# A change to a kernel

A Trainium2 kernel in raw Bass. Each change is traced through the code before it is run; then its result is given, and at the end why.

## The inputs

From the reference program:

~~~python
kernel_name = 'mk_vit_tower_postln_d1_tok_img768_r4_0e045a'
~~~

The reference program's inputs, by name, type and shape:

~~~text
x: float32 [64, 3, 224, 224]
L0_tok_W: float32 [192, 768]
L0_attn_log_slope: float32 [12]
L0_attn_Wq: float32 [192, 192]
L0_attn_Wk: float32 [192, 192]
L0_attn_Wv: float32 [192, 192]
L0_attn_Wo: float32 [192, 192]
L0_attn_Wg1: float32 [192, 16]
L0_attn_Wg2: float32 [16, 192]
L0_attn_ln_w: float32 [192]
L0_attn_ln_b: float32 [192]
L0_ffn_slots: float32 [64, 192]
L0_ffn_scale: float32 [64]
L0_ffn_fc1_weight: float32 [64, 192, 768]
L0_ffn_fc1_bias: float32 [64, 768]
L0_ffn_fc2_weight: float32 [64, 768, 192]
L0_ffn_fc2_bias: float32 [64, 192]
L0_ffn_norm_weight: float32 [192]
~~~

## The kernel

This version passes the check below. Parts that the changes do not touch are left out, as marked.

~~~python
from contextlib import ExitStack
import concourse.bass as bass
from concourse import mybir
F32 = mybir.dt.float32
F32R = mybir.dt.float32r
ALU = mybir.AluOpType
ACT = mybir.ActivationFunctionType
AX = mybir.AxisListType.X
NB, C_IN, IMG, PATCH = 64, 3, 224, 16
GRID = IMG // PATCH
TOK = GRID * GRID
T = TOK // 2
PT = 2 * TOK
NP = NB // 2
D = 192
KP = PATCH * PATCH * C_IN // 128
G = D // 2
H = 12
HD = D // H
HA = 8
HB = H - HA
DA, DB = HA * HD, HB * HD
COLS = PT + TOK
HX = HA + 2 * HB
RANK = 16
ZL, ZT = 32, 64
ZK = ZT + RANK
S = 64
F = 768
# ... lines 30 to 41 left out
PARTS = ((0, 2 * DEEP), (2 * DEEP, NP))
Y2 = 3
assert RING % Y2 == 0
BANK = 512
# ... lines 46 to 52 stand in the diff
    h2_dram = nc.dram_tensor("h2_dram", [NP, T, 4, D], F32, kind="Internal").ap()
    comb_dram = nc.dram_tensor("comb_dram", [NP, 128, TOK], F32, kind="Internal").ap()
    y2_dram = nc.dram_tensor("y2_dram", [S, 2, NP, D], F32, kind="Internal").ap()
    y2_rows = y2_dram.rearrange("(u s) a p d -> u (s a p) d", s=2)
    out_v = out.rearrange("b t d -> (b t) d").rearrange("(p x m) d -> p m x d", x=4, m=T)
    with ExitStack() as ctx:
        def sb(name, shape):
            return ctx.enter_context(nc.sbuf_tensor(name, shape, F32))
        def sb_r(name, shape):
            return ctx.enter_context(nc.sbuf_tensor(name, shape, F32R))
        def sem(name):
            return ctx.enter_context(nc.semaphore(name))
        ps = ctx.enter_context(nc.psum_tensor("ps", [128, 8, BANK], F32))
        yT0, yT1 = sb("yT0", [128, S, NB]), sb("yT1", [128, NU, NB])
        bias1, pick = sb_r("bias1", [128, F]), sb("pick", [128, S])
        pickb = sb_r("pickb", [128, 2, 3, NB])
        ident = sb("ident", [128, 128])
# ... lines 70 to 73 left out
        def placer(at):
            at = [at]
# ... lines 76 to 88 left out
        wqh, wql = place("wqh", [128, 2, D + RANK], F32R), place("wql", [128, 2, D + RANK], F32R)
        wkh, wkl = place("wkh", [128, 2, D], F32R), place("wkl", [128, 2, D], F32R)
        hT = place("hT", [128, 2, PT])
        hTh, hTl = place("hTh", [128, 2, PT], F32R), place("hTl", [128, 2, PT], F32R)
        kA, kB = place("kA", [128, PT]), place("kB", [128, TOK])
        qA, qB = place("qA", [128, 2, PT]), place("qB", [128, 2, TOK])
        zs, gw = place("zs", [ZK, PT], F32R), place("gw", [ZK, D], F32R)
        kts = place("kts", [T, 2 * D])
        wvh, wvl = place("wvh", [128, 2, D], F32R), place("wvl", [128, 2, D], F32R)
        qd = place("qd", [128, 3, T])
        state = place("state", [128, 3, 2 * HD])
        vpad = place("vpad", [T, 4, H * 32])
# ... lines 101 to 106 left out
        sl, slq = place("sl", [S, D]), place("slq", [S, D])
        bst = place("bst", [128, F])
        wvst, wo = place("wvst", [128, 2, D]), place("wo", [128, 2, D])
# ... lines 110 to 129 left out
        woh, wol = sb_r("woh", [128, 2, D]), sb_r("wol", [128, 2, D])
        hb = sb("hb", [T, 4, D])
        t2 = sb("t2", [T, 4, D])
        gn = sb("gn", [T, 4, D])
        h2 = sb("h2", [T, 4, D])
        xn = sb("xn", [T, 4, D])
        tokT = sb("tokT", [G, 2, PT])
        slT = sb("slT", [G, 2, S])
        mask, parity = sb("mask", [128, HA]), sb("parity", [128, 2])
# ... lines 139 to 143 left out
        slst = sb("slst", [S, 4])
        st1, mv1 = sb("st1", [T, 4, 6]), sb("mv1", [T, 4, 2])
        st2, mv2 = sb("st2", [T, 4, 6]), sb("mv2", [T, 4, 2])
        rstd1, ve1, ve2, ra = sb("rstd1", [T, 4]), sb("ve1", [T, 4]), sb("ve2", [T, 2, 4]), sb("ra", [T, 2, 4])
        rstd2, amp, mur = ra[:, 0], ra[:, 1], sb("mur", [T, 4])
        ss, nra, nrb, nrm, invn, cosc = (sb(n, [T, 4]) for n in ("ss", "nra", "nrb", "nrm", "invn", "cosc"))
        expo = sb("expo", [128, 4, 4])
        ve = sb("ve", [128, DEEP, 4])
        Es = sb("Es", [128, TOK])
        lneg, lsum, lrec = (sb(n, [128, 1]) for n in ("lneg", "lsum", "lrec"))
# ... lines 154 to 160 stand in the diff
        rstd3, nb3 = sb("rstd3", [T, DEEP, 4]), sb("nb3", [T, DEEP, 4])
        first_loaded, gst_zeroed = sem("first_loaded"), sem("gst_zeroed")
        loaded, ident_st, mask_st, dist_st = sem("loaded"), sem("ident_st"), sem("mask_st"), sem("dist_st")
        expo_st = sem("expo_st")
        zeroed, dec_exp, dec_rdy = sem("zeroed"), sem("dec_exp"), sem("dec_rdy")
        wo_halved, bias1_rdy, pick_sum = sem("wo_halved"), sem("bias1_rdy"), sem("pick_sum")
        sl_st, slT_mm, slT_sb = sem("sl_st"), sem("slT_mm"), sem("slT_sb")
# ... lines 168 to 174 stand in the diff
        w_split, tables = sem("w_split"), sem("tables")
        zh_rdy, zl_rdy = sem("zh_rdy"), sem("zl_rdy")
        g_mm, g_sb = sem("g_mm"), sem("g_sb")
        q_mm, q_sb = sem("q_mm"), sem("q_sb")
        v_mm, v_sb = sem("v_mm"), sem("v_sb")
        ht_mm, hb_sb = sem("ht_mm"), sem("hb_sb")
# ... lines 181 to 185 left out
        t1_rdy, t2_rdy = sem("t1_rdy"), sem("t2_rdy")
        mv2_rdy, ra_rdy = sem("mv2_rdy"), sem("ra_rdy")
        ve1_rdy, ve2_rdy, ve4_rdy, nrb_rdy = sem("ve1_rdy"), sem("ve2_rdy"), sem("ve4_rdy"), sem("nrb_rdy")
        mur_rdy = sem("mur_rdy")
        h2_rdy, gn_rdy, xn_rdy, ss_rdy = sem("h2_rdy"), sem("gn_rdy"), sem("xn_rdy"), sem("ss_rdy")
        nra_rdy, nrm_rdy, invn_rdy, cosc_rdy = (sem(n) for n in ("nra_rdy", "nrm_rdy", "invn_rdy", "cosc_rdy"))
        h2_stored = sem("h2_stored")
# ... lines 193 to 234 left out
        def at_start(w):
            return isinstance(w, int) and w == 0
        block = ctx.enter_context(nc.Block())
        @block.sync
        def _(sp):
# ... lines 240 to 254 left out
            def load_weights(u, n):
                sp.dma_start(w1v[n][:, :, :], fc1[u]).then_inc(w_loaded[n], 16)
                sp.dma_start(w2v[n][:, :, :, :], fc2[u]).then_inc(w_loaded[n], 16)
            def store_h2(j):
                sp.wait_ge(h2_rdy, 4 * j + 4)
                sp.dma_start(h2_dram[j], h2[:, :, :]).then_inc(h2_stored, 16)
            def store_comb(j):
                sp.wait_ge(cb_sb, j + 1)
                sp.dma_start(comb_dram[j], cst[:, :]).then_inc(comb_stored, 16)
            def load_x(i):
                sp.wait_ge(xl_rdy, KP * i)
                sp.dma_start(x_sb[:, :, :], xT[i]).then_inc(x_loaded, 16)
            load_x(1)
            def step(i, d):
                if d:
                    store_h2(i - 2)
                load_x(i + 2)
# ... lines 272 to 278 stand in the diff
            with sp.Fori(2, NP - 2) as i:
                step(i, True)
            store_h2(NP - 4)
            store_comb(NP - 4)
# ... lines 283 to 289 stand in the diff
            load_weights(2, 2)
            store_comb(NP - 3)
            sp.wait_ge(og_sb, 2 * NP)
            load_weights(3, 3)
            store_h2(NP - 2)
# ... lines 295 to 297 left out
            def load_comb(p, n):
                sp.dma_start(cbuf[:, n], comb_dram[p]).then_inc(cbuf_loaded[n], 16)
            def load_h2(p, n):
                sp.dma_start(h2r[:, n], h2_dram[p]).then_inc(h2r_loaded[n], 16)
            sp.wait_ge(h2_stored, 16 * NP)
            sp.wait_ge(comb_stored, 16 * NP)
# ... lines 304 to 314 left out
            def load_y2(u0, u1, p0, p1, there):
                for a in range(2):
                    rows = slice(64 * a + 2 * u0, 64 * a + 2 * u1)
# ... lines 318 to 337 left out
        def _(pool):
# ... lines 339 to 350 left out
            pool.affine_select(out=mask[:, :], in_=mask[:, :], compare_op=ALU.is_ge, fill=0.0, base=0,
                               pattern=[[-HD, HA]], channel_multiplier=1).then_inc(mask_st, 1)
            pool.wait_ge(mask_st, 2)
            pool.affine_select(out=mask[:, :], in_=mask[:, :], compare_op=ALU.is_ge, fill=0.0, base=HD - 1,
                               pattern=[[HD, HA]], channel_multiplier=-1).then_inc(mask_st, 1)
            pool.wait_ge(dist_st, 3)
            pool.tensor_scalar(dist[:, :], dist[:, :], 0.0, None, ALU.max).then_inc(dist_st, 1)
            def split_x(i, chunks):
                for k in chunks:
                    pool.wait_ge(xh_rdy, 2 * i + k // (KP // 2) + 1)
                    pool.tensor_tensor(xl[:, k], x_sb[:, k], xh[:, k].bitcast(F32), ALU.subtract)\
                        .then_inc(xl_rdy, 1)
            split_x(0, range(KP))
# ... lines 364 to 377 stand in the diff
                        .then_inc(hTl_rdy[0], 1)
                if c:
                    first_norm(i - 1, 0)
                if d:
# ... lines 382 to 387 stand in the diff
                    pool.tensor_tensor(qd[:, 0:2], qa[:, 0], qa[:, 1], ALU.add).then_inc(qs_rdy, 1)
                    pool.wait_ge(q_sb, 2 * i + 2)
                    pool.tensor_tensor(qd[:, 2], qB[:, 0, T:TOK], qB[:, 1, T:TOK], ALU.add).then_inc(qs_rdy, 1)
                    pool.wait_ge(qs_rdy, 2 * i + 1)
                    pool.tensor_tensor(qd[:, 0:2], qd[:, 0:2], qdec[:, 0].unsqueeze(1).to_broadcast([128, 2, T]),
                                       ALU.mult).then_inc(qd_rdy, 1)
# ... lines 394 to 402 stand in the diff
                    combine_weights(i - 2)
            def inverse_norms(j):
                pool.wait_ge(nrm_rdy, j + 1)
                pool.tensor_tensor(invn[:, :], nrm[:, :], expo[0:T, 0], ALU.pow).then_inc(invn_rdy, 1)
            def first_norm(j, x):
                c = slice(x, 4, 2)
                pool.wait_ge(mv1_rdy, 4 * j + 2 * x + 2)
                pool.tensor_tensor(ve1[:, c], mv1[:, c, 1], expo[0:T, 3, c], ALU.add).then_inc(ve1_rdy, 1)
                pool.wait_ge(ve1_rdy, 2 * j + x + 1)
                pool.tensor_tensor(rstd1[:, c], ve1[:, c], expo[0:T, 0, c], ALU.pow).then_inc(rstd1_rdy, 1)
            def token_scales(j):
                pool.wait_ge(mv2_rdy, 4 * j + 4)
                pool.tensor_tensor(ve2[:, 0], mv2[:, :, 1], expo[0:T, 3], ALU.add).then_inc(ve2_rdy, 1)
# ... lines 416 to 425 stand in the diff
                    pool.tensor_tensor(xn[0:T, t], gn[0:T, t], amp[:, t:t + 1].to_broadcast([T, D]), ALU.mult)\
                        .then_inc(xn_rdy, 1)
            def combine_weights(j):
                pool.wait_ge(crec_rdy, j + 1)
                pool.tensor_tensor(Cn[:, :, :], Ec[:, :, :], crec[:, :].unsqueeze(2).to_broadcast([T, 4, S]),
                                   ALU.mult).then_inc(Cn_rdy, 1)
            phase1(pool, step)
            pool.wait_ge(bias1_rdy, 2)
            pool.wait_ge(pick_sum, 1)
            def slot_step(u, n, v):
                if not (isinstance(u, int) and u < 2):
                    pool.wait_ge(fc1_mm, u - 1)
                src = pick[:, :].rearrange("p (u s) -> p u s", s=2)
# ... lines 439 to 465 left out
        def _(act):
# ... lines 467 to 471 left out
            act.activation(kdec[:, :], slope[:, :], ACT.Exp, scale=left[:, 0:1]).then_inc(tables, 1)
            for g in range(2):
                act.activation(qdec[:, g], steps[:, :], ACT.Exp, scale=rslope[:, g:g + 1]).then_inc(tables, 1)
# ... lines 475 to 478 left out
            def round_x(i, k):
                act.wait_ge(x_loaded, 16 * i + 16)
                c = slice(k * KP // 2, (k + 1) * KP // 2)
                act.activation(xh[:, c], x_sb[:, c], ACT.Copy).then_inc(xh_rdy, 1)
            for k in range(2):
                round_x(0, k)
            def step(i, a, c, d, d_before, more):
                if c:
# ... lines 487 to 524 stand in the diff
                    act.activation(gt[:, 0:PT], ps[:, 0, 0:PT], ACT.Tanh, scale=0.5).then_inc(g_sb, 1)
                    act.wait_ge(g_mm, 2 * i + 2)
                    for a in range(2):
# ... lines 528 to 550 stand in the diff
                    act.wait_ge(h2_stored, 16 * j)
# ... lines 552 to 562 stand in the diff
                               accum_out=lsum[:, 0:1]).then_inc(Es_rdy, 1)
                act.wait_ge(Lc_rdy, j + 1)
                act.activation(Ec[:, :, :], Lc[:, :, :], ACT.Exp).then_inc(Ec_rdy, 1)
            def dispatch(j, d_before):
                act.wait_ge(dt_mm, j + 1)
                act.activation(DT[:, :, :], ps[0:T, 0, 0:256].rearrange("p (c s) -> p c s", c=2),
                               ACT.Copy).then_inc(DT_sb, 1)
                act.wait_ge(lrec_rdy, j + 1)
                act.wait_ge(y_mm, j + 1)
                act.activation(ysb[:, :], ps[:, 1, 0:D], ACT.Identity, scale=lrec[:, 0:1]).then_inc(y_sb, 1)
# ... lines 573 to 575 left out
                act.activation(cst[:, :], ps[:, 4, 0:TOK], ACT.Copy).then_inc(cb_sb, 1)
# ... lines 577 to 604 left out
        def _(dve):
# ... lines 606 to 623 left out
            dve.tensor_tensor(wl[:, :, :], wst[:, :, 0:128], wh[:, :, :].bitcast(F32), ALU.subtract).then_inc(w_split, 1)
# ... lines 625 to 627 left out
            dve.tensor_copy(wqh[:, :, :], wqst[:, :, :]).then_inc(w_split, 1)
            dve.tensor_copy(wkh[:, :, :], wkst[:, :, :]).then_inc(w_split, 1)
            dve.tensor_copy(gw[:, :], gst[:, :]).then_inc(w_split, 1)
            dve.tensor_copy(wvh[:, :, :], wvst[:, :, :]).then_inc(w_split, 1)
            dve.wait_ge(w_split, 8)
            dve.tensor_tensor(wvl[:, :, :], wvst[:, :, :], wvh[:, :, :].bitcast(F32), ALU.subtract).then_inc(w_split, 1)
            dve.tensor_tensor(wql[:, :, :], wqst[:, :, :], wqh[:, :, :].bitcast(F32), ALU.subtract).then_inc(w_split, 1)
# ... lines 635 to 661 stand in the diff
                return ps[0:T, SC_AT + 2 * (t % 2) + t // 2, 0:D]
            def statistics(j, x):
# ... lines 664 to 677 left out
            def residual(j, x):
                dve.wait_ge(rstd1_rdy, 2 * j + x + 1)
                for a, t in enumerate(tiles(x)):
                    dve.wait_ge(t1_rdy, 4 * j + 2 * x + a + 1)
                    dve.scalar_tensor_tensor(t2[0:T, t], t2[0:T, t], rstd1[:, t:t + 1], hb[0:T, t],
                                             ALU.mult, ALU.add).then_inc(t2_rdy, 1)
# ... lines 684 to 690 left out
            def tokens(j):
                dve.wait_ge(mv2_rdy, 4 * j + 4)
# ... lines 693 to 698 stand in the diff
            def token_norms(j):
                dve.wait_ge(ss_rdy, 4 * j + 4)
                dve.wait_ge(ra_rdy, j + 1)
                dve.tensor_tensor(nra[:, :], ss[:, :], amp, ALU.mult).then_inc(nra_rdy, 1)
                dve.wait_ge(nra_rdy, j + 1)
# ... lines 704 to 713 stand in the diff
                dve.wait_ge(sc_mm, 3 * i + k + 1)
                src = ps[0:T, SC_AT:SC_AT + 4, 0:PT].rearrange("p r (c n) -> p r c n", c=2)
                dst = p_sb[:, k % 2].rearrange("p c (r n) -> p r c n", r=4)
# ... lines 717 to 720 left out
            def gated(i, g):
# ... lines 722 to 724 left out
                dve.scalar_tensor_tensor(og[:, c], gt[:, c], 1.0, ps[:, 6 + g, 0:(PT, TOK)[g]],
                                         ALU.add, ALU.mult).then_inc(og_sb, 1)
            def cosines(j):
                dve.wait_ge(lg_mm, j + 1)
                dve.wait_ge(cosc_rdy, j + 1)
                lg = ps[0:T, 6:8, LG_AT:LG_AT + 2 * S].rearrange("p x (t s) -> p x t s", s=S)
                dve.tensor_tensor(Lt[:, :, :].rearrange("p (t x) s -> p x t s", x=2), lg,
                                  cosc[:, :].rearrange("p (x t) -> p x t", x=2).unsqueeze(3)
                                  .to_broadcast([T, 2, 2, S]), ALU.mult).then_inc(Lt_rdy, 1)
                dve.wait_ge(Lt_rdy, j + 1)
                dve.reduce_max(cmx[:, :], Lt[:, :, :], AX).then_inc(cmx_rdy, 1)
                dve.wait_ge(cmx_rdy, j + 1)
                dve.tensor_tensor(Lc[:, :, :], Lt[:, :, :], cmx[:, :].unsqueeze(2).to_broadcast([T, 4, S]),
                                  ALU.subtract).then_inc(Lc_rdy, 1)
            def slot_maxima(j):
                dve.wait_ge(lt_mm, j + 1)
                dve.reduce_max(lneg[:, :], ps[:, 0, 0:TOK], AX, negate=True).then_inc(lneg_rdy, 1)
            def sums(j):
                dve.wait_ge(Es_rdy, j + 1)
                dve.reciprocal(lrec[:, :], lsum[:, :]).then_inc(lrec_rdy, 1)
                dve.wait_ge(Ec_rdy, j + 1)
                dve.reduce_sum(csum[:, :], Ec[:, :, :], AX).then_inc(csum_rdy, 1)
                dve.wait_ge(csum_rdy, j + 1)
# ... lines 748 to 761 stand in the diff
                    dve.tensor_tensor(hTl[:, 1], hT[:, 1], hTh[:, 1].bitcast(F32), ALU.subtract)\
                        .then_inc(hTl_rdy[1], 1)
# ... lines 764 to 773 stand in the diff
                    dve.wait_ge(ht_mm, i + 1)
                    dve.tensor_tensor(hb[:, :, :].rearrange("p (x t) d -> p x t d", x=2),
# ... lines 776 to 787 stand in the diff
                if a:
                    decay(i, 0)
                    dve.wait_ge(kt_mm, i + 1)
                    dve.tensor_tensor(kts[:, :].rearrange("p (h d) -> p h d", d=HD),
                                      ps[0:T, 6, 0:2 * D].rearrange("p (h d) -> p h d", d=HD),
                                      kdec[:, :].unsqueeze(2).to_broadcast([T, 2 * H, HD]),
                                      ALU.mult).then_inc(kts_rdy, 1)
# ... lines 795 to 798 left out
                    dve.tensor_tensor(state[:, :, :].rearrange("p x (q d) -> p x q d", d=HD),
                                      ps[:, 7, 0:6 * HD].rearrange("p (x q d) -> p x q d", q=2, d=HD),
                                      parity[:, :].unsqueeze(1).unsqueeze(3).to_broadcast([128, 3, 2, HD]),
                                      ALU.mult).then_inc(s_sb, 1)
                if d:
# ... lines 804 to 811 stand in the diff
                dve.wait_ge(tr_mm, u + 1)
                dve.tensor_copy(hgT[:, :, :].rearrange("p (x j) b -> p x (j b)", x=2), ps[:, 2:4, 0:FH])\
                    .then_inc(hgT_rdy, 1)
                if not (isinstance(u, int) and u < Y2):
# ... lines 816 to 836 left out
            def shift(p, n):
                dve.wait_ge(rstd3_rdy, p + 1)
                dve.scalar_tensor_tensor(nb3[:, n], mv3[:, n, :, 0], -1.0, rstd3[:, n],
                                         ALU.mult, ALU.mult).then_inc(nb3_rdy, 1)
# ... lines 841 to 843 left out
        def _(pe):
            pe.wait_ge(w_split, 4)
            pe.wait_ge(pick_sum, 1)
            def idle_products(bank, count):
                for _ in range(count):
                    pe.matmul(ps[:, bank, 0:128], ident[:, :], ident[:, :], start=True, stop=True)
            def product(out, hi, lo, x_hi, x_lo, start, stop):
# ... lines 851 to 872 stand in the diff
                pe.wait_ge(ident_st, 2)
                pe.wait_ge(sl_st, 5)
                for k in range(2):
                    mm = pe.transpose(ps[0:G, 5, k * S:(k + 1) * S], slq[:, k * G:(k + 1) * G], ident[0:S, 0:S])
# ... lines 877 to 882 stand in the diff
                for a in range(2):
                    n = slice((2 * a + x) * T, (2 * a + x + 1) * T)
                    product(ps[0:T, SC_AT + 2 * x + a, 0:D], ogh[:, n], ogl[:, n], woh[:, 0], wol[:, 0], True, False)
                n = slice(PT + x * T, PT + (x + 1) * T)
                for o, w in ((ogh, wol), (ogl, woh), (ogh, woh)):
                    for a in range(2):
                        rows = slice(DB * a, DB * a + DB)
# ... lines 890 to 892 left out
            def embed(i, g, c):
                if c:
                    pe.wait_ge(g_sb, 2 * i - 1 + g)
                for k in range(KP):
                    if g == 0:
                        pe.wait_ge(xl_rdy, KP * i + k + 1)
                        mm = product(ps[:, 0, 0:PT], wh[:, k], wl[:, k], xh[:, k], xl[:, k], k == 0, k == KP - 1)
                    else:
                        pe.matmul(ps[:, 1, 0:PT], whl[:, k], xl[:, k], start=(k == 0), stop=False)
                        mm = pe.matmul(ps[:, 1, 0:PT], whl[:, k], xh[:, k], start=False, stop=(k == KP - 1))
# ... lines 903 to 918 stand in the diff
                        rows = slice(32 * r, 32 * r + 32)
                        keys, queries = (kA, qA) if k < 2 else (kB, qB)
                        mm = pe.matmul(ps[0:T, SC_AT + r, mt * TOK:(mt + 1) * TOK].rearrange("p (b n) -> p b n", b=2),
                                       keys[rows, n], queries[rows, :, n], start=True, stop=True)
                mm.then_inc(sc_mm, 1)
            def keys_turned(i):
                pe.wait_ge(k_sb, 2 * i + 2)
                pe.wait_ge(hb_sb, i + 1)
                for a in range(2):
                    pe.transpose(ps[0:T, 6, a * DA:(a + 1) * DA], kA[:, a * TOK:a * TOK + T], ident[:, :])
                pe.transpose(ps[0:T, 6, 2 * DA:2 * D], kB[:, 0:T], ident[:, :]).then_inc(kt_mm, 1)
            def states(i):
                pe.wait_ge(kts_rdy, i + 1)
                pe.wait_ge(v_sb, 2 * i + 2)
# ... lines 933 to 941 left out
            def values(i, k):
# ... lines 943 to 949 left out
                for mt in range(2):
                    for odd in range(2):
                        for r in range(4):
                            a, h = (k, 2 * r + odd) if k < 2 else (r // 2, HA + 2 * (r % 2) + odd)
                            at = (a * TOK if k < 2 else 0) + mt * T
# ... lines 955 to 962 left out
            def carried(i, g):
                for x in ((0, 1), (2,))[g]:
                    for r in range(4):
                        rows, at = slice(32 * r, 32 * r + 32), (x * TOK if x < 2 else 0) + T
# ... lines 967 to 988 left out
            def logits(j):
                pe.wait_ge(tokT_sb, j + 1)
                for t in range(4):
                    at = LG_AT + S * (t % 2)
# ... lines 993 to 1006 left out
            def slot_inputs(j):
                pe.wait_ge(xn_rdy, 4 * j + 4)
                pe.wait_ge(DT_sb, j + 1)
                for k in range(2):
                    for a in range(2):
                        mm = pe.matmul(ps[64 * a:64 * a + 64, 1, 0:D], DT[:, k, 64 * a:64 * a + 64],
# ... lines 1013 to 1027 stand in the diff
                    embed(i, 0, c)
                if c:
                    if not a:
# ... lines 1031 to 1045 left out
                    logits(i - 2)
                if a:
                    h_turned(i, 1)
# ... lines 1049 to 1080 stand in the diff
                    if d:
                        pe.wait_ge(g_sb, 2 * i + 1)
                        logits_turned(i - 2)
# ... lines 1084 to 1103 left out
                    carried(i, 1)
                if d:
                    if c and not a:
# ... lines 1107 to 1112 stand in the diff
            def half_of(s, x):
                return s if x == 0 else 1 - s
            def fc2_pair(u, n):
                pe.wait_ge(hgT_rdy, u + 1)
                if not (isinstance(u, int) and u < 2):
                    pe.wait_ge(y2st_rdy, u - 1)
                for k in range(FJ):
                    for s in range(2):
                        at = 64 * half_of(s, k // 3)
# ... lines 1122 to 1124 left out
            def slot_step(u, n, v):
# ... lines 1126 to 1135 left out
                for x in range(2):
                    f = slice(x * FH, (x + 1) * FH)
                    for s in range(2):
                        at = 64 * half_of(s, x)
                        pe.matmul(ps[at:at + 64, x, 0:FH], y_u[:, u, s], w1v[n][:, s, f], start=False, stop=False)
                for x in range(2):
                    f = slice(x * FH, (x + 1) * FH)
                    for s in range(2):
                        at, half = 64 * half_of(s, x), slice(64 * s, 64 * s + 64)
# ... lines 1145 to 1173 left out
def kernel(**inputs):
# ... lines 1175 to 1179 left out
    def rows(w):
# ... lines 1181 to 1215 left out
~~~

## The check

Each version is built for the chip and then run in the instruction-level simulator with its race detector on. The run must end, and the outputs must be finite and agree with the reference within bounds. A version can fail by a data race, a semaphore race, a deadlock, NaN or inf, wrong values, a read of memory that it has not written, or a refusal by the build. The simulator fills memory that was never written with NaN and refuses most reads of bytes that still belong to an earlier tile.

## Change 1, to the kernel above

~~~diff
--- before.py
+++ after.py
@@ -46,7 +46,7 @@
 EPS = 1e-5
 assert 2 * DB == DA == 128
 SC_AT = 2
-V_AT = (2, 7)
+K_AT, Q_AT, V_AT = 2, 0, (4, 7)
 LG_AT = 2 * D
 def vit_tower(nc, xT, W, Wq, Wk, Wv, Wo, Wg1, Wg2, log_slope, row_slope, ln_w, ln_b, slots, scale, fc1, fc1b, fc2, fc2b,
               norm_w, out):
@@ -154,7 +154,7 @@
         DT = sb("DT", [T, 2, 128])
         Lt, Lc, Ec, Cn = (sb(n, [T, 4, S]) for n in ("Lt", "Lc", "Ec", "Cn"))
         cmx, csum, crec = (sb(n, [T, 4]) for n in ("cmx", "csum", "crec"))
-        ysb = sb("ysb", [128, D])
+        ysb, ysq = sb("ysb", [128, D]), sb("ysq", [T, 4, D])
         warm = sb("warm", [1, 2])
         cst = sb("cst", [128, TOK])
         st3, mv3 = sb("st3", [T, DEEP, 4, 6]), sb("mv3", [T, DEEP, 4, 2])
@@ -168,7 +168,7 @@
         x_loaded = sem("x_loaded")
         hT_mm, hT_sb = sem("hT_mm"), sem("hT_sb")
         xh_rdy, xl_rdy = sem("xh_rdy"), sem("xl_rdy")
-        hTh_rdy, hTl_rdy = sem("hTh_rdy"), [sem("hTl0_rdy"), sem("hTl1_rdy")]
+        hlo_sb, hx_rdy, hTh_rdy, hTl_rdy = sem("hlo_sb"), sem("hx_rdy"), sem("hTh_rdy"), [sem("hTl0_rdy"), sem("hTl1_rdy")]
         k_mm, k_sb = sem("k_mm"), sem("k_sb")
         qs_rdy, qd_rdy, parity_rdy = sem("qs_rdy"), sem("qd_rdy"), sem("parity_rdy")
         kt_mm, kts_rdy, s_mm, s_sb = sem("kt_mm"), sem("kts_rdy"), sem("s_mm"), sem("s_sb")
@@ -272,7 +272,7 @@
                 if d:
                     store_comb(i - 2)
             step(0, False)
-            sp.wait_ge(k_mm, 2)
+            sp.wait_ge(slT_sb, 1)
             for n in range(EARLY, RING):
                 load_weights(n, n)
             step(1, False)
@@ -283,7 +283,7 @@
             store_h2(NP - 3)
             sp.wait_ge(hT_mm, 2 * NP)
             load_weights(0, 0)
-            sp.wait_ge(k_mm, 2 * NP)
+            sp.wait_ge(q_mm, 2 * NP)
             load_weights(1, 1)
             sp.wait_ge(qd_rdy, 2 * NP)
             sp.wait_ge(sc_mm, 3 * NP)
@@ -364,14 +364,13 @@
             pool.wait_ge(dec_exp, HX)
             pool.affine_select(out=dec[:, :, :], in_=dec[:, :, :], compare_op=ALU.is_ge, fill=0.0, base=0,
                                pattern=[[0, HX], [1, T]], channel_multiplier=-1).then_inc(dec_rdy, 1)
-            pool.wait_ge(sl_st, 1)
             pool.wait_ge(expo_st, 4)
-            pool.tensor_tensor(slst[:, 1:2], slst[:, 0:1], expo[0:S, 1, 0:1], ALU.pow).then_inc(sl_st, 1)
-            pool.wait_ge(sl_st, 2)
-            pool.tensor_scalar(slst[:, 1:2], slst[:, 1:2], EPS, None, ALU.max).then_inc(sl_st, 1)
+            def slot_norms():
+                pool.wait_ge(sl_st, 1)
+                pool.tensor_tensor(slst[:, 1:2], slst[:, 0:1], expo[0:S, 1, 0:1], ALU.pow).then_inc(sl_st, 1)
+                pool.wait_ge(sl_st, 2)
+                pool.tensor_scalar(slst[:, 1:2], slst[:, 1:2], EPS, None, ALU.max).then_inc(sl_st, 1)
             def step(i, a, c, d, d_before, more):
-                if d:
-                    inverse_norms(i - 2)
                 if a:
                     pool.wait_ge(hTh_rdy, 2 * i + 1)
                     pool.tensor_tensor(hTl[:, 0], hT[:, 0], hTh[:, 0].bitcast(F32), ALU.subtract)\
@@ -382,6 +381,8 @@
                     scaled_tokens(i - 2)
                 if c:
                     first_norm(i - 1, 1)
+                if d:
+                    inverse_norms(i - 2)
                 if a:
                     pool.wait_ge(q_sb, 2 * i + 1)
                     qa = qA[:, :, :].rearrange("p b (a c m) -> p b a c m", a=2, c=2)[:, :, :, 1]
@@ -394,9 +395,9 @@
                     pool.wait_ge(qs_rdy, 2 * i + 2)
                     pool.tensor_tensor(qd[:, 2], qd[:, 2], qdec[:, 1], ALU.mult).then_inc(qd_rdy, 1)
                 if more:
-                    if c:
-                        pool.wait_ge(gn_rdy, 4 * i)
                     split_x(i + 1, range(KP))
+                if at_start(i):
+                    slot_norms()
                 if c:
                     token_scales(i - 1)
                 if d:
@@ -416,10 +417,13 @@
                 pool.tensor_scalar(ve2[:, 1], mv2[:, :, 1], 1.0 + EPS, EPS * EPS, ALU.mult, ALU.add)\
                     .then_inc(ve2_rdy, 1)
                 pool.wait_ge(ve2_rdy, 2 * j + 2)
+                if not (isinstance(j, int) and j == 0):
+                    pool.wait_ge(cosc_rdy, j)
                 pool.tensor_tensor(ra[:, :, :], ve2[:, :, :], expo[0:T, 0].unsqueeze(1).to_broadcast([T, 2, 4]),
                                    ALU.pow).then_inc(ra_rdy, 1)
             def scaled_tokens(j):
                 pool.wait_ge(ra_rdy, j + 1)
+                pool.wait_ge(gn_rdy, 4 * j + 4)
                 if not (isinstance(j, int) and j == 0):
                     pool.wait_ge(y_mm, j)
                 for t in range(4):
@@ -487,38 +491,55 @@
                     for g, n in enumerate((slice(0, PT), slice(PT, COLS))):
                         act.wait_ge(og_sb, 2 * i - 1 + g)
                         act.activation(ogh[:, n], og[:, n], ACT.Copy).then_inc(ogh_rdy, 1)
-                if d:
+                if d and a:
                     second_norm(i - 2)
                 if a:
-                    turned_h(i, 0)
+                    turned_h(i)
                 if d:
                     act.wait_ge(tokT_mm, i - 1)
                     act.activation(tokT[:, :, :], ps[0:G, 6:8, 0:PT], ACT.Copy).then_inc(tokT_sb, 1)
-                if a:
+                    if a or c:
+                        squares(i - 2)
+                    if not a:
+                        second_norm(i - 2)
+                if a:
+                    act.wait_ge(hT_mm, 2 * i + 2)
+                    act.activation(kA[0:64, :], ps[64:128, 1, 0:PT], ACT.Copy).then_inc(hlo_sb, 1)
+                    act.wait_ge(hx_rdy, 2 * i + 2)
+                    act.activation(hTh[:, 1], hT[:, 1], ACT.Copy).then_inc(hTh_rdy, 1)
                     use_table(ACT.Silu)
-                    turned_h(i, 1)
-                if more:
-                    for k in range(2):
-                        round_x(i + 1, k)
-                if a:
+                    if more:
+                        round_x(i + 1, 0)
+                    act.wait_ge(k_mm, 2 * i + 1)
+                    act.activation(kA[:, :], ps[:, K_AT, 0:PT], ACT.Silu).then_inc(k_sb, 1)
+                    act.wait_ge(k_mm, 2 * i + 2)
+                    for a in range(2):
+                        last = act.activation(kB[DB * a:DB * a + DB], ps[0:DB, K_AT + 1, a * TOK:(a + 1) * TOK],
+                                              ACT.Silu)
+                    last.then_inc(k_sb, 1)
                     act.wait_ge(q_mm, 2 * i + 1)
-                    act.activation(qA[:, 0], ps[:, 0, 0:PT], ACT.Silu, scale=parity[:, 0:1])
-                    act.activation(qA[:, 1], ps[:, 0, 0:PT], ACT.Silu, scale=parity[:, 1:2]).then_inc(q_sb, 1)
+                    act.activation(qA[:, 0], ps[:, Q_AT, 0:PT], ACT.Silu, scale=parity[:, 0:1])
+                    act.activation(qA[:, 1], ps[:, Q_AT, 0:PT], ACT.Silu, scale=parity[:, 1:2]).then_inc(q_sb, 1)
+                    act.wait_ge(v_mm, 2 * i + 1)
+                    act.activation(vpad[:, 0:2].rearrange("p t (j q d) -> p t j q d", q=4, d=HD)[:, :, :, 0:4:3, :],
+                                   ps[0:T, V_AT[0]:V_AT[0] + 2, 0:D].rearrange("p t (j q d) -> p t j q d", q=2, d=HD),
+                                   ACT.Silu).then_inc(v_sb, 1)
                     act.wait_ge(q_mm, 2 * i + 2)
                     for row in (0, ZT):
-                        act.activation(zs[row:row + RANK, :], ps[DB:DB + RANK, 1, 0:PT], ACT.Copy).then_inc(zh_rdy, 1)
+                        act.activation(zs[row:row + RANK, :], ps[DB:DB + RANK, Q_AT + 1, 0:PT], ACT.Copy)\
+                            .then_inc(zh_rdy, 1)
                     for a in range(2):
                         for b in range(2):
-                            last = act.activation(qB[DB * a:DB * a + DB, b], ps[0:DB, 1, a * TOK:(a + 1) * TOK],
+                            last = act.activation(qB[DB * a:DB * a + DB, b],
+                                                  ps[0:DB, Q_AT + 1, a * TOK:(a + 1) * TOK],
                                                   ACT.Silu, scale=parity[0:DB, b:b + 1])
                     last.then_inc(q_sb, 1)
-                    turned_v(i, 0)
-                    act.wait_ge(k_mm, 2 * i + 1)
-                    act.activation(kA[:, :], ps[:, 0, 0:PT], ACT.Silu).then_inc(k_sb, 1)
-                    act.wait_ge(k_mm, 2 * i + 2)
-                    for a in range(2):
-                        last = act.activation(kB[DB * a:DB * a + DB], ps[0:DB, 1, a * TOK:(a + 1) * TOK], ACT.Silu)
-                    last.then_inc(k_sb, 1)
+                    act.wait_ge(v_mm, 2 * i + 2)
+                    act.activation(vpad[:, 2:4].rearrange("p t (j q d) -> p (t j) q d", q=4, d=HD)[:, :, 0:4:3, :],
+                                   ps[0:T, V_AT[1], 0:2 * D].rearrange("p (j q d) -> p j q d", q=2, d=HD),
+                                   ACT.Silu).then_inc(v_sb, 1)
+                    if more:
+                        round_x(i + 1, 1)
                     if c:
                         act.wait_ge(og_sb, 2 * i)
                     act.wait_ge(g_mm, 2 * i + 1)
@@ -528,23 +549,16 @@
                         last = act.activation(gt[DB * a:DB * a + DB, PT:COLS], ps[0:DB, 1, a * TOK:(a + 1) * TOK],
                                               ACT.Tanh, scale=0.5)
                     last.then_inc(g_sb, 1)
-                    turned_v(i, 1)
-                if c:
-                    squares = h2 if a else hb
-                    if a and not (isinstance(i, int) and i == 1):
-                        act.wait_ge(h2_stored, 16 * (i - 1))
-                    for t in range(4):
-                        act.wait_ge(gn_rdy, 4 * (i - 1) + t + 1)
-                        act.activation(squares[0:T, t], gn[0:T, t], ACT.Square, accum_out=ss[:, t:t + 1]).then_inc(ss_rdy, 1)
+                elif c:
+                    squares(i - 1)
                 if d:
                     use_table(ACT.Exp)
                     exponentials(i - 2)
                     dispatch(i - 2, d_before)
-            def turned_v(i, a):
-                act.wait_ge(v_mm, 2 * i + a + 1)
-                dst = vpad[:, 2 * a:2 * a + 2].rearrange("p t (j q d) -> p (t j) q d", q=4, d=HD)
-                src = ps[0:T, V_AT[a], 0:2 * D].rearrange("p (j q d) -> p j q d", q=2, d=HD)
-                act.activation(dst[:, :, 0:4:3, :], src, ACT.Silu).then_inc(v_sb, 1)
+            def squares(j):
+                for t in range(4):
+                    act.wait_ge(gn_rdy, 4 * j + t + 1)
+                    act.activation(ysq[:, t], gn[0:T, t], ACT.Square, accum_out=ss[:, t:t + 1]).then_inc(ss_rdy, 1)
             def second_norm(j):
                 act.wait_ge(mur_rdy, j + 1)
                 if not (isinstance(j, int) and j == 0):
@@ -552,11 +566,11 @@
                 for t in range(4):
                     act.activation(h2[0:T, t], t2[0:T, t], ACT.Identity, scale=ra[:, 0, t:t + 1],
                                    bias=mur[:, t:t + 1]).then_inc(h2_rdy, 1)
-            def turned_h(i, k):
-                act.wait_ge(hT_mm, 2 * i + k + 1)
-                act.activation(hT[:, k], ps[:, k, 0:PT], ACT.Copy).then_inc(hT_sb, 1)
-                act.wait_ge(hT_sb, 2 * i + k + 1)
-                act.activation(hTh[:, k], hT[:, k], ACT.Copy).then_inc(hTh_rdy, 1)
+            def turned_h(i):
+                act.wait_ge(hT_mm, 2 * i + 1)
+                act.activation(hT[:, 0], ps[:, 0, 0:PT], ACT.Copy).then_inc(hT_sb, 1)
+                act.wait_ge(hT_sb, i + 1)
+                act.activation(hTh[:, 0], hT[:, 0], ACT.Copy).then_inc(hTh_rdy, 1)
             def exponentials(j):
                 act.wait_ge(lneg_rdy, j + 1)
                 act.activation(Es[:, :], ps[:, 0, 0:TOK], ACT.Exp, bias=lneg[:, 0:1],
@@ -635,27 +649,29 @@
             dve.tensor_tensor(wkl[:, :, :], wkst[:, :, :], wkh[:, :, :].bitcast(F32), ALU.subtract).then_inc(w_split, 1)
             low = slice(ZT, ZK)
             dve.tensor_tensor(gw[low, :], gst[low, :], gw[low, :].bitcast(F32), ALU.subtract).then_inc(w_split, 1)
-            dve.tensor_scalar(woh[:, :, :], wo[:, :, :], 0.5, None, ALU.mult).then_inc(wo_halved, 1)
-            dve.wait_ge(wo_halved, 1)
-            dve.scalar_tensor_tensor(wol[:, :, :], wo[:, :, :], 0.5, woh[:, :, :].bitcast(F32),
-                                     ALU.mult, ALU.subtract).then_inc(wo_halved, 1)
-            dve.tensor_tensor_reduce(out=slq[:, :], in0=sl[:, :], in1=sl[:, :], scale=1.0, scalar=0.0,
-                                     op0=ALU.mult, op1=ALU.add, accum_out=slst[:, 0:1]).then_inc(sl_st, 1)
-            dve.wait_ge(sl_st, 3)
-            dve.reciprocal(slst[:, 2:3], slst[:, 1:2]).then_inc(sl_st, 1)
-            dve.wait_ge(sl_st, 4)
-            dve.tensor_scalar(slq[:, :], sl[:, :], slst[:, 2:3], slst[:, 3:4], ALU.mult, ALU.mult)\
-                .then_inc(sl_st, 1)
-            dve.tensor_copy(bias1[:, :], bst[:, :]).then_inc(bias1_rdy, 1)
-            dve.wait_ge(bias1_rdy, 1)
-            dve.tensor_tensor(bias1[S:128, :], bst[S:128, :], bias1[S:128, :].bitcast(F32), ALU.subtract)\
-                .then_inc(bias1_rdy, 1)
-            dve.wait_ge(slT_mm, 1)
-            dve.tensor_copy(slT[:, :, :], ps[0:G, 5, 0:2 * S].rearrange("p (k s) -> p k s", k=2))\
-                .then_inc(slT_sb, 1)
             dve.wait_ge(parity_rdy, 2)
             dve.wait_ge(dec_rdy, 1)
             dve.wait_ge(tables, 3)
+            def output_weights():
+                dve.tensor_scalar(woh[:, :, :], wo[:, :, :], 0.5, None, ALU.mult).then_inc(wo_halved, 1)
+                dve.wait_ge(wo_halved, 1)
+                dve.scalar_tensor_tensor(wol[:, :, :], wo[:, :, :], 0.5, woh[:, :, :].bitcast(F32),
+                                         ALU.mult, ALU.subtract).then_inc(wo_halved, 1)
+            def slot_rows():
+                dve.tensor_tensor_reduce(out=slq[:, :], in0=sl[:, :], in1=sl[:, :], scale=1.0, scalar=0.0,
+                                         op0=ALU.mult, op1=ALU.add, accum_out=slst[:, 0:1]).then_inc(sl_st, 1)
+                dve.tensor_copy(bias1[:, :], bst[:, :]).then_inc(bias1_rdy, 1)
+                dve.wait_ge(bias1_rdy, 1)
+                dve.tensor_tensor(bias1[S:128, :], bst[S:128, :], bias1[S:128, :].bitcast(F32), ALU.subtract)\
+                    .then_inc(bias1_rdy, 1)
+                dve.wait_ge(sl_st, 3)
+                dve.reciprocal(slst[:, 2:3], slst[:, 1:2]).then_inc(sl_st, 1)
+                dve.wait_ge(sl_st, 4)
+                dve.tensor_scalar(slq[:, :], sl[:, :], slst[:, 2:3], slst[:, 3:4], ALU.mult, ALU.mult)\
+                    .then_inc(sl_st, 1)
+                dve.wait_ge(slT_mm, 1)
+                dve.tensor_copy(slT[:, :, :], ps[0:G, 5, 0:2 * S].rearrange("p (k s) -> p k s", k=2))\
+                    .then_inc(slT_sb, 1)
             def tiles(x):
                 return (x, 2 + x)
             def product_of(t):
@@ -693,6 +709,7 @@
                 if not (isinstance(j, int) and j == 0):
                     dve.wait_ge(xn_rdy, 4 * j)
                     dve.wait_ge(tokT_mm, j)
+                    dve.wait_ge(ss_rdy, 4 * j)
                 for t in range(4):
                     dve.scalar_tensor_tensor(gn[0:T, t], t2[0:T, t], mv2[:, t, 0:1], nw[:, :],
                                              ALU.subtract, ALU.mult).then_inc(gn_rdy, 1)
@@ -704,10 +721,17 @@
                 dve.tensor_tensor(nrb[:, :], nra[:, :], amp, ALU.mult).then_inc(nrb_rdy, 1)
                 dve.wait_ge(nrb_rdy, j + 1)
                 dve.tensor_scalar(nrm[:, :], nrb[:, :], EPS * EPS, None, ALU.max).then_inc(nrm_rdy, 1)
+            def mean_shifts(j):
+                dve.wait_ge(ra_rdy, j + 1)
                 dve.scalar_tensor_tensor(mur[:, :], mv2[:, :, 0], -1.0, rstd2, ALU.mult, ALU.mult).then_inc(mur_rdy, 1)
             def cosine_scales(j):
                 dve.wait_ge(invn_rdy, j + 1)
                 dve.tensor_tensor(cosc[:, :], amp, invn[:, :], ALU.mult).then_inc(cosc_rdy, 1)
+            def summed_h(i):
+                dve.wait_ge(hlo_sb, i + 1)
+                for x in range(2):
+                    dve.tensor_tensor(hT[64 * x:64 * x + 64, 1], ps[0:64, 1, 0:PT], kA[0:64, :],
+                                      ALU.add)                        .then_inc(hx_rdy, 1)
             def decay(i, k):
                 if k == 2:
                     dve.wait_ge(val_mm, 3 * i + 1)
@@ -748,14 +772,20 @@
                 dve.reciprocal(crec[:, :], csum[:, :]).then_inc(crec_rdy, 1)
             def step(i, a, c, d, d_before, more):
                 if d:
-                    token_norms(i - 2)
+                    mean_shifts(i - 2)
                 if c:
                     for g, n in enumerate((slice(0, PT), slice(PT, COLS))):
                         dve.wait_ge(ogh_rdy, 2 * i - 1 + g)
                         dve.tensor_tensor(ogl[:, n], og[:, n], ogh[:, n].bitcast(F32), ALU.subtract)\
                             .then_inc(ogl_rdy, 1)
+                if d and (a or c):
+                    tokens(i - 2)
+                if c:
                     first_norm(i - 1, 0)
                     residual(i - 1, 0)
+                if a:
+                    summed_h(i)
+                if c:
                     residual_statistics(i - 1, 0)
                 if a:
                     dve.wait_ge(hTh_rdy, 2 * i + 2)
@@ -764,10 +794,12 @@
                 if c:
                     first_norm(i - 1, 1)
                 if d:
-                    cosine_scales(i - 2)
+                    token_norms(i - 2)
                 if c:
                     residual(i - 1, 1)
                     residual_statistics(i - 1, 1)
+                if d:
+                    cosine_scales(i - 2)
                 if a:
                     if c:
                         dve.wait_ge(t2_rdy, 4 * i)
@@ -776,12 +808,13 @@
                                       ps[0:T, 6:8, 0:2 * D].rearrange("p x (t d) -> p x t d", t=2),
                                       lnb[:, :].unsqueeze(1).unsqueeze(1).to_broadcast([T, 2, 2, D]), ALU.add)\
                         .then_inc(hb_sb, 1)
-                    dve.wait_ge(q_sb, 2 * i + 2)
-                    dve.tensor_tensor(zs[ZL:ZL + RANK, :], ps[DB:DB + RANK, 1, 0:PT], zs[0:RANK, :].bitcast(F32),
+                if d:
+                    cosines(i - 2)
+                if a:
+                    dve.wait_ge(zh_rdy, 2 * i + 2)
+                    dve.tensor_tensor(zs[ZL:ZL + RANK, :], ps[DB:DB + RANK, Q_AT + 1, 0:PT], zs[0:RANK, :].bitcast(F32),
                                       ALU.subtract).then_inc(zl_rdy, 1)
-                if d:
-                    cosines(i - 2)
-                if c:
+                if c and not a:
                     tokens(i - 1)
                 if d and not a:
                     slot_maxima(i - 2)
@@ -804,8 +837,12 @@
                     sums(i - 2)
                 if a:
                     decay(i, 2)
+                    if at_start(i):
+                        output_weights()
                     gated(i, 0)
                     gated(i, 1)
+                    if at_start(i):
+                        slot_rows()
             phase1(dve, step)
             def slot_step(u, n, v):
                 m = n % Y2
@@ -851,22 +888,47 @@
                 pe.matmul(out, hi, x_lo, start=start, stop=False)
                 pe.matmul(out, lo, x_hi, start=False, stop=False)
                 return pe.matmul(out, hi, x_hi, start=False, stop=stop)
-            def project(i, g, hi, lo, done, more=0):
-                m = slice(0, DA) if g == 0 else slice(DA, D + more)
-                for k in range(2):
-                    pe.wait_ge(hTl_rdy[k], i + 1)
-                    mm = product(ps[0:m.stop - m.start, g, 0:PT], hi[:, k, m], lo[:, k, m], hTh[:, k], hTl[:, k],
-                                 k == 0, k == 1)
-                mm.then_inc(done, 1)
+            def project(i, bank, hi, lo, done, more=0):
+                groups = (slice(0, DA), slice(DA, D + more))
+                pe.wait_ge(hTl_rdy[0], i + 1)
+                for g, m in enumerate(groups):
+                    product(ps[0:m.stop - m.start, bank + g, 0:PT], hi[:, 0, m], lo[:, 0, m], hTh[:, 0], hTl[:, 0],
+                            True, False)
+                pe.wait_ge(hTl_rdy[1], i + 1)
+                for w, h in ((hi, hTl), (lo, hTh), (hi, hTh)):
+                    for g, m in enumerate(groups):
+                        rows = slice(64 * g, 64 * g + 64)
+                        mm = pe.matmul(ps[0:m.stop - m.start, bank + g, 0:PT], w[rows, 1, m], h[rows, 1],
+                                       start=False, stop=(w is hi and h is hTh))
+                        if w is hi and h is hTh:
+                            mm.then_inc(done, 1)
             def rows_of_v(i, a):
-                for t in (2 * a, 2 * a + 1):
-                    for k in range(2):
-                        n = slice(t * T, (t + 1) * T)
-                        mm = product(ps[0:T, V_AT[a], (t % 2) * D:(t % 2) * D + D],
-                                     hTh[:, k, n], hTl[:, k, n], wvh[:, k], wvl[:, k], k == 0, k == 1)
+                def at(mt):
+                    return ps[0:T, V_AT[0] + mt, 0:D] if a == 0 else ps[0:T, V_AT[1], mt * D:(mt + 1) * D]
+                def whole(mt):
+                    n = slice((2 * a + mt) * T, (2 * a + mt + 1) * T)
+                    product(at(mt), hTh[:, 0, n], hTl[:, 0, n], wvh[:, 0], wvl[:, 0], True, False)
+                def half(mt, h, w):
+                    x, n = mt if a == 0 else 0, (2 * a + mt) * T
+                    rows = slice(64 * x, 64 * x + 64)
+                    return pe.matmul(at(mt), h[rows, 1, n:n + T], w[rows, 1],
+                                     start=False, stop=(h is hTh and w is wvh))
+                pairs = ((hTh, wvl), (hTl, wvh), (hTh, wvh))
+                if a == 0:
+                    for mt in range(2):
+                        whole(mt)
+                    for h, w in pairs:
+                        for mt in range(2):
+                            mm = half(mt, h, w)
+                else:
+                    for mt in range(2):
+                        whole(mt)
+                        for h, w in pairs:
+                            mm = half(mt, h, w)
                 mm.then_inc(v_mm, 1)
             def gate(i):
-                pe.wait_ge(k_sb, 2 * i + 2)
+                pe.wait_ge(q_sb, 2 * i + 2)
+                pe.wait_ge(zl_rdy, i + 1)
                 pe.matmul(ps[:, 0, 0:PT], gw[:, 0:DA], zs[:, :], start=True, stop=True).then_inc(g_mm, 1)
                 pe.matmul(ps[0:DB, 1, 0:PT], gw[:, DA:D], zs[:, :], start=True, stop=True).then_inc(g_mm, 1)
             def slots_turned():
@@ -877,6 +939,8 @@
                 mm.then_inc(slT_mm, 1)
             def project_out(j, x, d_before):
                 pe.wait_ge(ogl_rdy, 2 * j + 2)
+                if at_start(j):
+                    pe.wait_ge((wo_halved, slT_sb)[x], 2 - x)
                 if x == 1 and d_before:
                     pe.wait_ge(cb_sb, j - 1)
                     pe.wait_ge(yT_sb, 2 * j - 2)
@@ -903,16 +967,11 @@
                 mm.then_inc(hT_mm, 1)
             def scores(i, k, c):
                 if k == 0:
-                    pe.wait_ge(k_sb, 2 * i + 1)
+                    pe.wait_ge(k_sb, 2 * i + 2)
+                    pe.wait_ge(q_sb, 2 * i + 1)
                     pe.wait_ge(v_sb, 2 * i + 1)
-                    if c:
-                        pe.wait_ge(t1_rdy, 4 * i)
-                    if at_start(i):
-                        pe.wait_ge(slT_sb, 1)
                 else:
                     pe.wait_ge(p_rdy, 3 * i + k)
-                    if k == 2:
-                        pe.wait_ge(k_sb, 2 * i + 2)
                 for mt in range(2):
                     n = slice(k * TOK + mt * T, k * TOK + mt * T + T) if k < 2 else slice(mt * T, mt * T + T)
                     for r in range(4):
@@ -1013,15 +1072,18 @@
                                        xn[0:T, 2 * a + k], start=(k == 0), stop=(k == 1))
                 mm.then_inc(y_mm, 1)
             def h_turned(i, k):
-                pe.wait_ge(hT_sb, 2 * i + k + 1)
-                for t in range(4):
-                    at = (t % 2) * D
-                    if k == 0:
-                        mm = pe.transpose(ps[0:T, 6 + t // 2, at:at + 128], hT[:, 0, t * T:(t + 1) * T], ident[:, :])
-                    else:
-                        mm = pe.matmul(ps[0:T, 6 + t // 2, at + 128:at + D], hT[:, 1, t * T:(t + 1) * T], pick[:, :],
-                                       start=True, stop=True)
-                if k == 1:
+                if k == 0:
+                    pe.wait_ge(hT_sb, i + 1)
+                    for t in range(4):
+                        at = (t % 2) * D
+                        pe.transpose(ps[0:T, 6 + t // 2, at:at + 128], hT[:, 0, t * T:(t + 1) * T], ident[:, :])
+                else:
+                    pe.wait_ge(hx_rdy, 2 * i + 2)
+                    for mt in range(2):
+                        for a in range(2):
+                            rows, at, n = slice(64 * a, 64 * a + 64), mt * D + 128, (2 * a + mt) * T
+                            mm = pe.matmul(ps[0:T, 6 + a, at:at + 64], hT[rows, 1, n:n + T],
+                                           ident[rows, rows], start=True, stop=True)
                     mm.then_inc(ht_mm, 1)
             def step(i, a, c, d, d_before, more):
                 if a:
@@ -1049,32 +1111,26 @@
                     if at_start(i):
                         pe.wait_ge(loaded, 16 * N_LOADS)
                         pe.wait_ge(w_split, 12)
-                        pe.wait_ge(wo_halved, 2)
-                        slots_turned()
-                    project(i, 0, wqh, wql, q_mm)
-                    project(i, 1, wqh, wql, q_mm, more=RANK)
                     if c:
                         pe.wait_ge(t1_rdy, 4 * i - 2)
+                    project(i, K_AT, wkh, wkl, k_mm)
+                    project(i, Q_AT, wqh, wql, q_mm, more=RANK)
+                    if c:
+                        pe.wait_ge(t1_rdy, 4 * i)
                     rows_of_v(i, 0)
                 if d and not a:
                     idle_products(1, 12 if c else 2)
                     logits_turned(i - 2)
                 if a:
-                    pe.wait_ge(q_sb, 2 * i + 1)
-                    project(i, 0, wkh, wkl, k_mm)
+                    pe.wait_ge(hb_sb, i + 1)
                     if d:
-                        pe.wait_ge(hb_sb, i + 1)
                         logits(i - 2)
-                    pe.wait_ge(q_sb, 2 * i + 2)
-                    pe.wait_ge(zl_rdy, i + 1)
-                    project(i, 1, wkh, wkl, k_mm)
                     scores(i, 0, c)
-                    gate(i)
-                    pe.wait_ge(hb_sb, i + 1)
                     if d:
                         pe.wait_ge(Lt_rdy, i - 1)
                     rows_of_v(i, 1)
                     keys_turned(i)
+                    gate(i)
                     scores(i, 1, c)
                     values(i, 0)
                     states(i)
@@ -1107,6 +1163,8 @@
                         pe.wait_ge(t1_rdy, 4 * i)
                     combine_turned(i - 2)
                     slot_inputs_turned(i - 2)
+                if at_start(i):
+                    slots_turned()
             phase1(pe, step)
             pe.wait_ge(cb_sb, NP)
             pe.wait_ge(yT_sb, 2 * NP)
~~~

### Trace

1. Hunks in order:
- Constants: `K_AT, Q_AT, V_AT = 2, 0, (4, 7)`. K goes to banks 2,3, Q to 0,1, first V pair to 4,5, second to 7.
- New `ysq` [T,4,192], 3072 bytes a partition; new semaphores `hlo_sb`, `hx_rdy`.
- SP: late weight loads wait `slT_sb` 1; `load_weights(1,1)` waits `q_mm`.
- Pool: `slot_norms` moves into step 0; `inverse_norms` moves later; a `gn_rdy` wait leaves `split_x`; waits on `cosc_rdy` and `gn_rdy` appear.
- ACT: new order K, Q, V; low half of h copied into `kA[0:64]`; squares go to `ysq`; `second_norm` and `turned_h` change.
- DVE: slot and output-weight setup moves to the end of step 0; `mean_shifts`, `summed_h`, `tokens(i-2)` and `cosines` are rearranged; `zs` waits `zh_rdy`.
- PE: 64-row halves in `project`, `rows_of_v`, `h_turned`; `gate` and `slots_turned` move.

2. Does the half-row arithmetic hold? Bank 1 holds wh·x in rows 0-63 and wl·x in rows 64-127. The old code contracted all 128 rows of `hT[:,1]`, so rows 64-127 of the weights had to repeat rows 0-63. `summed_h` writes the sum into both halves, and each group contracts one half: `rows = slice(64 * g, 64 * g + 64)`. Equal result. In `h_turned`, t = 2a+mt, so n = t·T, bank 6+a, column mt·192+128: the old placement. `ident[rows, rows]` is an identity for both a.

3. Row tiles and PSUM bits. The Trainium skill's PSUM page warns that different row tiles may not write one bank together. `project` sends rows 0-63 to bank+0 and rows 64-127 to bank+1. `rows_of_v(a=0)` uses banks 4 and 5; `h_turned` uses 6 and 7. For a=1, x is 0 for both halves, all in bank 7, and each group finishes before the next `start=True`, so cleared bits hurt nothing. That explains the two loop shapes.

4. `kA[0:64]` as scratch. ACT writes it after `hT_mm` 2i+2. Earlier PE reads of kA (scores, keys_turned of i-1) precede embed(i,1); the tensor-engine page says matmuls complete in program order. DVE waits `hlo_sb` i+1, one increment a trip. ACT waits `hx_rdy` 2i+2 before both `hTh[:,1]` and the SiLU write of kA. DVE has one PSUM and one SBUF input, both at partition 0; legal. Bank 1 is then overwritten by Q, issued after K, which waits `hTl_rdy[1]`, behind `summed_h`.

5. `hT[:,1]` overwritten at i: the ACT reader of i-1 is covered by DVE's `hTh_rdy` wait; PE readers by `hT_mm` through `hlo_sb`; DVE's own read by `hTl_rdy[1]`, which PE waits for ahead of that `hT_mm`.

6. Banks 2-5. K into 2,3 waits `t1_rdy` 4i-2, which covers x=0 (banks 2,3). V into 4,5 waits `t1_rdy` 4i. Scores overwrite 2-5 after `k_sb` 2i+2, `v_sb` 2i+1 and `q_sb` 2i+1. The dropped `t1_rdy` in scores is now earlier in the same PE stream.

7. Bank 1 between ACT and DVE: after `zh_rdy` 2i+2 DVE reads partitions 64-79 while ACT may read 0-63 for qB. Is that a collision? Quadrant 2 against quadrants 0 and 1; the PSUM page measures different quadrants of one bank as clean, and both are reads. `gate` waits `q_sb` 2i+2 and `zl_rdy` i+1 before writing banks 0,1.

8. Banks 6,7: PE waits `hb_sb` i+1, logits write columns 384 on, `Lt_rdy` i-1 precedes V in bank 7 and keys in bank 6. ACT's V read precedes `states`, which waits `v_sb` 2i+2.

9. Setup moved to step 0. `sl_st` runs: DVE 1, Pool 2,3, DVE 4,5. Pool reaches `slot_norms` after `split_x(1)`, which needs `round_x(1,1)`, behind `v_mm` 2; PE reaches that without slot data. PE waits `sl_st` 5 only at the end of step 0. Bank 5 then: DVE's decay(0,2) precedes that increment. `project_out(0,0)` waits `wo_halved` 2, `project_out(0,1)` (banks 4,5) waits `slT_sb` 1. SP's late ring loads wait `slT_sb` 1, behind every staging read by DVE and slots_turned. SP issued load_x(2) before that wait, so step 1 has its x. The staging addresses are left out.

10. Middle trip, i=5. DVE: mean_shifts(3), ogl, tokens(3), first_norm(4,0), residual(4,0), summed_h(5). Pool: hTl, first_norm(4,0), scaled_tokens(3) with `gn_rdy` 16, then first_norm(4,1), inverse_norms(3). ACT: ogh, second_norm(3), turned_h, tokT, squares(3), low half. `summed_h` needs ACT past tokT, hence PE past token_features(3), hence gn(3), whose tokens(3) comes earlier on DVE. No cycle. token_norms(3) has `ss_rdy` 16; inverse norms then feed cosine_scales(3). cosines(3) needs logits, which PE issues before waiting for `zl_rdy`.

11. Overwrites in the token chain: gn is guarded by `xn_rdy`, `tokT_mm` and `ss_rdy` 4j. ss of j is rewritten after gn of j, behind token_norms(j-1) on DVE. `amp` is guarded by `cosc_rdy` j; `ra[:,0]` and t2 against second_norm rest on a wait in the omitted lines of DVE's first_norm, where old code needed it too. tokens(i-2) reads t2 before first_norm(i-1) rewrites it, and mv2 before residual_statistics(i-1) rewrites it.

12. Last trips. i=NP: squares(NP-2), second_norm(NP-2), then `elif c` squares(NP-1); DVE does tokens(NP-2), later tokens(NP-1). The latter waits `ss_rdy` 4(NP-1), supplied by squares(NP-2). i=NP+1: no squares, and token_norms finds 4·NP. Could second_norm behind tokT at NP block DVE? Pool first_norm(NP-1,0) needs only mv1; a t2 write waiting on `h2_rdy` after the statistics leaves Pool and PE moving. The exact position is not printed. The rebinding `for a in range(2)` leaves a=1, inside the taken branch only.

13. Dropped `gn_rdy` in split_x: xl overwrites are held by `xh_rdy`, which ACT raises after `hT_mm` 2i+2, so embed(i) is over. `q_mm` 2·NP is behind all K products in PE order, so it frees the same weights.

14. Operand shape: the new V activation is written with free dims 2,6,2,16 on both sides. Two semaphores and 3 KiB are small growth.

15. No printed line gives a fault. The riskiest access is the ACT copy into `kA[0:64]` with DVE's read-back; `act.wait_ge(hx_rdy, 2 * i + 2)` and `dve.wait_ge(hlo_sb, i + 1)` close it. Remaining doubt lies in omitted aliasing and the t2 guard at step NP. The forecast is a pass.

Verdict before the run: it passes the check (chance of passing: 77 in 100).

### Result

The version passed the check. It also gave the right result on a Trainium2 chip.

## Why change 1 passed

A near version failed with a data race:

~~~text
RaceCondition: Single-core race (core 0)
WRITE(ra) without proper synchronization with prior op READ(ra) which is DVE instruction #1688, but this WRITE is only synchronized with DVE instructions through #1687.
Prior Instruction I-2035 : DVE TensorTensor wait:S[invn_rdy]>=30 out=[dt.float32@cosc_set:[[4, 98], [1, 4]]] in=[dt.float32@ra_set+4:[[8, 98], [1, 4]], dt.float32@invn_set:[[4, 98], [1, 4]]] op=AluOpType.mult  update:S[cosc_rdy]++1
Current Instruction I-650 :  PL TensorTensor wait:S[ve2_rdy]>=62 out=[dt.float32@ra_set:[[8, 98], [1, 8]]] in=[dt.float32@ve2_set:[[8, 98], [1, 8]], dt.float32@expo_set:[[16, 98], [0, 2], [1, 4]]] op=AluOpType.pow  update:S[ra_rdy]++1
~~~

From that version to this one:

~~~diff
--- before.py
+++ after.py
@@ -418,4 +418,6 @@
                     .then_inc(ve2_rdy, 1)
                 pool.wait_ge(ve2_rdy, 2 * j + 2)
+                if not (isinstance(j, int) and j == 0):
+                    pool.wait_ge(cosc_rdy, j)
                 pool.tensor_tensor(ra[:, :, :], ve2[:, :, :], expo[0:T, 0].unsqueeze(1).to_broadcast([T, 2, 4]),
                                    ALU.pow).then_inc(ra_rdy, 1)
~~~

The place where the near version broke is `ra`. `cosine_scales(j)` reads `amp`, which is `ra[:,1]`, on DVE, and Pool's `token_scales(j+1)` rewrites all of `ra`. Before the change, DVE issued `cosine_scales(i - 2)` ahead of `residual(i - 1, 1)` and `residual_statistics(i - 1, 1)`. The Pool wait `mv2_rdy, 4 * j + 4` therefore likely covered the read; the increment of `mv2_rdy` is not printed. The change moves `cosine_scales(i - 2)` behind those statistics, so `mv2_rdy` likely no longer covers it; the message shows that nothing else did for the pair it names.

The added `pool.wait_ge(cosc_rdy, j)` supplies the order. The near version lacks exactly this wait. Its message names the pair: DVE waits `invn_rdy` >= 30, so j = 29, and raises `cosc_rdy` to 30. Pool waits `ve2_rdy` >= 62, so 2j + 2 = 62 and j = 30. Pool was ordered only through DVE #1687, and the reader is #1688. With the wait, Pool needs `cosc_rdy` 30, which is the reader's own completion.

The rule, from the message and from the code: a write on another engine must wait, directly or through other engines, on a count raised by the last reader, or by a later compute instruction or drain of the reader's engine. The chip result of the near version is not run.

The trace in hindsight. Step 11 decided it: it names `cosc_rdy` j as the guard of `amp`, the very line that the near version lacks. It does not show that `cosine_scales` had moved past the statistics that likely raise `mv2_rdy`, and step 15 puts the greatest risk at `kA[0:64]` instead. Step 2's repeated weight rows are inferred, and steps 9, 11, 12 and 13 lean on left-out lines: staging addresses, the t2 guard and the weight ring. The simulator pass settles the doubt about order and the t2 guard at step NP as far as the checker goes, and the matching values support step 2. The correct chip result shows one good run there.

To carry over. When a reader is moved later on its engine, check whether the other engine's rewrite still waits, directly or through other engines, on a count raised by that reader or by a later compute instruction or drain of its engine; here `mv2_rdy` likely stopped covering the read of `amp`, and `cosc_rdy` had to take over.
